# First full version of the modulated-linear plus top-2-of-8 MoE FFN kernel: projection and routing, on-chip slot table, and a pipelined expert loop with row gather and scatter-add

A Trainium2 kernel in raw Bass, reviewed for correctness before it was run.

## The reference

~~~python
import numpy as np
import jax
import jax.numpy as jnp
def _softmax(x, axis=-1):
    return jax.nn.softmax(x, axis=axis)
def _gelu(x):
    return jax.nn.gelu(x, approximate=True)
def _silu(x):
    return jax.nn.silu(x)
def _sigmoid(x):
    return jax.nn.sigmoid(x)
def _layernorm(x, axis=-1, eps=1e-05):
    m = jnp.mean(x, axis=axis, keepdims=True)
    v = jnp.var(x, axis=axis, keepdims=True)
    return (x - m) / jnp.sqrt(v + eps)
def _scatter_add(tgt, idx, src, axis=0):
    return tgt.at[idx].add(src)
def _segment_sum(src, seg, n):
    return jax.ops.segment_sum(src, seg, n)
kernel_name = 'mk_adaln_ffn_d1_seqx_r4_ede8f9'
def setup_inputs(seed: int=0):
    np.random.seed(seed)
    _w = jnp.asarray
    def _rec_inputs():
        import jax
        import jax.numpy as jnp
        _rk = jax.random.key(seed)
        x = -0.000125 + 0.9999 * jax.random.normal(jax.random.fold_in(_rk, 1), (32, 256, 256), jnp.float32)
        _lenS = 256 - jax.random.randint(jax.random.fold_in(_rk, 7), (32,), 0, max(1, 256 // 4) + 1, jnp.int32)
        _lenS2 = 256 - jax.random.randint(jax.random.fold_in(_rk, 8), (32,), 0, max(1, 256 // 4) + 1, jnp.int32)
        cond_1024 = 0.00513981 + 1.0024 * jax.random.normal(jax.random.fold_in(_rk, 11), (32, 256), jnp.float32)
        return (x, cond_1024)
    x, cond_1024 = _rec_inputs()
    def _L0_cond_setup():
        import jax, jax.numpy as jnp
        import numpy as np
        IN_FEATURES = 256
        OUT_FEATURES = 256
        BATCH = 32
        SEQ = 256
        EPS = 1e-08
        key = jax.random.key(seed)
        k1, k2, k3 = jax.random.split(key, 3)
        Efou = jax.random.normal(k1, (BATCH, SEQ, IN_FEATURES), dtype=jnp.float32)
        y = jax.random.normal(k2, (BATCH, IN_FEATURES), dtype=jnp.float32)
        weight = jax.random.normal(k3, (IN_FEATURES, OUT_FEATURES), dtype=jnp.float32)
        return {'Efou': Efou, 'y': y, 'weight': weight}
    _L0_cond_all = _L0_cond_setup()
    _L0_cond_in = {k: v for k, v in _L0_cond_all.items() if k in ('weight',)}
    del _L0_cond_all
    def _L0_ffn_setup():
        import jax, jax.numpy as jnp
        import numpy as np
        B, S, D = (4, 512, 256)
        EXP = 4
        H = EXP * D
        E = 8
        TOP_K = 2
        key = jax.random.key(seed)
        ks = jax.random.split(key, 8)
        scale1 = 1.0 / np.sqrt(D)
        scale2 = 1.0 / np.sqrt(H)
        x = jax.random.normal(ks[0], (B, S, D), dtype=jnp.float32)
        W1 = jax.random.uniform(ks[1], (E, D, H), jnp.float32, -scale1, scale1)
        b1 = jax.random.uniform(ks[2], (E, H), jnp.float32, -scale1, scale1)
        W2 = jax.random.uniform(ks[3], (E, H, D), jnp.float32, -scale2, scale2)
        b2 = jax.random.uniform(ks[4], (E, D), jnp.float32, -scale2, scale2)
        Wr = jax.random.uniform(ks[5], (D, E), jnp.float32, -scale1, scale1)
        br = jax.random.uniform(ks[6], (E,), jnp.float32, -scale1, scale1)
        return {'input_emb': x, 'W1': W1, 'b1': b1, 'W2': W2, 'b2': b2, 'Wr': Wr, 'br': br}
    _L0_ffn_all = _L0_ffn_setup()
    _L0_ffn_in = {k: v for k, v in _L0_ffn_all.items() if k in ('W1', 'b1', 'W2', 'b2', 'Wr', 'br')}
    del _L0_ffn_all
    return {'x': x, 'cond_1024': cond_1024, 'L0_cond_weight': _L0_cond_in['weight'], 'L0_ffn_W1': _L0_ffn_in['W1'], 'L0_ffn_b1': _L0_ffn_in['b1'], 'L0_ffn_W2': _L0_ffn_in['W2'], 'L0_ffn_b2': _L0_ffn_in['b2'], 'L0_ffn_Wr': _L0_ffn_in['Wr'], 'L0_ffn_br': _L0_ffn_in['br']}
def reference(x, cond_1024, L0_cond_weight, L0_ffn_W1, L0_ffn_b1, L0_ffn_W2, L0_ffn_b2, L0_ffn_Wr, L0_ffn_br):
    import jax
    import jax.numpy as jnp
    def _L0_cond_ref(Efou, y, weight):
        import jax, jax.numpy as jnp
        import numpy as np
        IN_FEATURES = 256
        OUT_FEATURES = 256
        BATCH = 32
        SEQ = 256
        EPS = 1e-08
        scale = 1.0 / np.sqrt(np.float32(weight.shape[0]))
        ys = y * scale
        d = jax.lax.rsqrt(jnp.einsum('bi,io->bo', ys * ys, weight * weight) + EPS)
        out = jnp.einsum('bsi,io->bso', Efou * ys[:, None, :], weight) * d[:, None, :]
        return out
    def _L0_ffn_ref(input_emb, W1, b1, W2, b2, Wr, br):
        import jax, jax.numpy as jnp
        import numpy as np
        B, S, D = (4, 512, 256)
        EXP = 4
        H = EXP * D
        E = 8
        TOP_K = 2
        logits = jnp.einsum('bsd,de->bse', input_emb, Wr) + br
        route_w = jax.nn.softmax(logits, axis=-1)
        _, topk_idx = jax.lax.top_k(route_w, TOP_K)
        mask = jax.nn.one_hot(topk_idx, E, dtype=route_w.dtype).sum(-2)
        routed = route_w * mask
        routed = routed / routed.sum(axis=-1, keepdims=True)
        h = jax.nn.relu(jnp.einsum('bsd,edh->ebsh', input_emb, W1) + b1[:, None, None, :])
        expert_out = jnp.einsum('ebsh,ehd->ebsd', h, W2) + b2[:, None, None, :]
        return jnp.einsum('bse,ebsd->bsd', routed, expert_out)
    x = x + _L0_ffn_ref(_L0_cond_ref(x, cond_1024, L0_cond_weight), L0_ffn_W1, L0_ffn_b1, L0_ffn_W2, L0_ffn_b2, L0_ffn_Wr, L0_ffn_br)
    return x
_drawn_inputs = setup_inputs
def setup_inputs(seed=0):
    import zlib
    import numpy as np
    out = dict(_drawn_inputs(seed))
    spreads = {}
    factors = {'L0_ffn_b1': 5.447, 'L0_ffn_b2': 4.419}
    for name, (base, spread) in spreads.items():
        noise = np.random.default_rng([zlib.crc32(name.encode()), seed]).standard_normal(out[name].shape)
        drawn = base * np.exp(spread * noise) if base else spread * noise
        out[name] = jnp.asarray(drawn.astype(out[name].dtype))
    for name, factor in factors.items():
        out[name] = (out[name] * factor).astype(out[name].dtype)
    return out
~~~

## The kernel

A first version; none has passed the check yet.

The kernel computes the demodulated projection and the router logits with split fp32r matmuls, then picks two experts per token. It sorts the token-expert pairs into 384-row blocks of one expert each by means of one-hot matmuls. A dynamic loop over the blocks gathers rows of z, runs both FFN products with hi/lo splits, scales by the routing weight and scatter-adds onto a copy of x. SBUF is saved by letting the buffers of the projection, the table and the expert loop share addresses, with hand-placed semaphores between five engines.

~~~python
import concourse.bass as bass
from concourse import mybir
from contextlib import ExitStack
def bass_adaln_moe_ffn(
    nc: bass.Bass,
    x: bass.AP,
    xT: bass.AP,
    condT: bass.AP,
    w: bass.AP,
    wT: bass.AP,
    wr: bass.AP,
    br: bass.AP,
    experts: bass.AP,
    b1: bass.AP,
    b2: bass.AP,
    out: bass.AP,
):
    f32 = mybir.dt.float32
    f32r = mybir.dt.float32r
    bf16 = mybir.dt.bfloat16
    i32 = mybir.dt.int32
    ALU = mybir.AluOpType
    ACT = mybir.ActivationFunctionType
    AX = mybir.AxisListType
    ds = bass.ds
    P = 128
    T, D = x.shape
    DC = D // P
    B = condT.shape[2]
    S = T // B
    ST = S // P
    NT = T // P
    E = br.shape[0]
    HC = b1.shape[2]
    NQ = experts.shape[1]
    CQ = HC // NQ
    QW = experts.shape[3]
    W1Q = DC * CQ * P
    TOPK = 2
    Q = (out.shape[0] - T) // P
    TB = Q * P
    MAXB = (TOPK * T + E * (TB - 1)) // TB
    NSC = MAXB * Q
    NJ = -(-T // TB)
    ZW = D + E
    EPS = 1e-8
    LAG = 2
    NHP = 2
    NHX = 4
    U = 4
    XG = 2
    IP = 8
    z_rows = nc.dram_tensor("z_rows", (T + TB, ZW), f32, kind="Internal").ap()
    d_rows = nc.dram_tensor("d_rows", (B, ZW), f32, kind="Internal").ap()
    ctx = ExitStack()
    with ctx:
        def sb(name, shape, dt, stack=ctx):
            return stack.enter_context(nc.sbuf_tensor(name, shape, dt))
        def sem(name):
            return ctx.enter_context(nc.semaphore(name))
        idx_all = sb("idx_all", [P, NSC + Q], i32)
        block_expert = sb("block_expert", [P, MAXB + 1], i32)
        n_blocks = sb("n_blocks", [P, 2], i32)
        b1_all = sb("b1_all", [P, E, HC], f32)
        b2_all = sb("b2_all", [P, E, D], f32)
        ident = sb("ident", [P, P], f32)
        zero = sb("zero", [P, ZW], f32)
        raw = [sb(f"raw{k}", [P, QW], f32) for k in range(NQ)]
        cond_sb = sb("cond_sb", [P, DC, B], f32)
        ys = sb("ys", [P, DC, B], f32)
        ys2 = sb("ys2", [P, DC, B], f32)
        w_sb = sb("w_sb", [P, DC, D], f32)
        wT_sb = sb("wT_sb", [P, DC, D], f32)
        w2_sb = sb("w2_sb", [P, DC, D], f32)
        wr_sb = sb("wr_sb", [P, DC, E], f32)
        v = sb("v", [P, DC, B], f32)
        root = sb("root", [P, DC, B], f32)
        rough = sb("rough", [P, DC, B], f32)
        fix = sb("fix", [P, DC, B], f32)
        dT = sb("dT", [P, DC, B], f32)
        dwr = sb("dwr", [P, DC, B, E], f32)
        m_all = sb("m_all", [P, 2, DC, B * E], f32r)
        d_sb = sb("d_sb", [B, ZW], f32)
        br_rep = sb("br_rep", [P, E], f32)
        logit = sb("logit", [P, NT, E], f32)
        prob = sb("prob", [P, NT, E], f32)
        tie = sb("tie", [P, NT, E], f32)
        first = sb("first", [P, NT, E], f32)
        second = sb("second", [P, NT, E], f32)
        top = sb("top", [P, NT], f32)
        top2 = sb("top2", [P, NT], f32)
        prefer = sb("prefer", [P, E], f32)
        chosen = sb("chosen", [P, NT * E], bf16)
        before = sb("before", [P, P], bf16)
        ones_bf = sb("ones_bf", [P, P], bf16)
        ones = sb("ones", [P, E * NT], f32)
        per_tile = sb("per_tile", [P, E * NT], f32)
        seen = sb("seen", [P, E * NT], f32)
        start_e = sb("start_e", [P, E], f32)
        count_e = sb("count_e", [P, E], f32)
        nb_e = sb("nb_e", [P, E], f32)
        nb_end = sb("nb_end", [P, E], f32)
        shift_e = sb("shift_e", [P, E], f32)
        steps = sb("steps", [P, NJ], f32)
        more = sb("more", [P, E, NJ], f32)
        blocks = sb("blocks", [P, MAXB + 1], f32)
        past = sb("past", [P, MAXB + 1, E], f32)
        ended = sb("ended", [P, MAXB + 1], f32)
        slot = sb("slot", [P, NT, TOPK], f32)
        slot_i = sb("slot_i", [P, NT * TOPK], i32)
        row_i = sb("row_i", [P, NT * TOPK], i32)
        col_i = sb("col_i", [P, NT * TOPK], i32)
        slot_col = sb("slot_col", [P, NT * TOPK], f32)
        slot_row = sb("slot_row", [P, NT * TOPK], f32)
        token = sb("token", [P, NT], f32)
        code = sb("code", [P, NT], f32)
        iota_row = sb("iota_row", [P, P], f32)
        iota_col = sb("iota_col", [P, NSC], f32)
        zero_r = sb("zero_r", [P, NSC], f32r)
        spare = sb("spare", [P, NSC + Q], f32)
        is_free = sb("is_free", [P, NSC], f32)
        over = sb("over", [P, NSC], f32)
        stage_a = ExitStack()
        d_rep = sb("d_rep", [P, B, ZW], f32, stage_a)
        x_buf = sb("x_buf", [P, U // XG, DC, XG * S], f32, stage_a)
        x_hi = [sb(f"x_hi{u}", [P, DC, S], f32r, stage_a) for u in range(2)]
        x_lo = [sb(f"x_lo{u}", [P, DC, S], f32r, stage_a) for u in range(2)]
        w_m = [sb(f"w_m{u}", [P, 2, DC, ZW], f32r, stage_a) for u in range(2)]
        z_all = sb("z_all", [P, NT, ZW], f32, stage_a)
        stage_a.close()
        stage_r = ExitStack()
        row_hot = [sb(f"row_hot{g}", [P, IP, P], f32r, stage_r) for g in range(2)]
        col_hot = [sb(f"col_hot{g}", [P, IP, NSC], f32r, stage_r) for g in range(2)]
        stage_r.close()
        stage_b = ExitStack()
        w_hi = [sb(f"w_hi{k}", [P, QW], f32r, stage_b) for k in range(NQ)]
        w_lo = [sb(f"w_lo{k}", [P, QW], f32r, stage_b) for k in range(NQ)]
        h = [sb(f"h{i}", [P, TB], f32, stage_b) for i in range(NHP)]
        h_hi = [sb(f"h_hi{i}", [P, TB], f32r, stage_b) for i in range(NHX)]
        h_lo = [sb(f"h_lo{i}", [P, TB], f32r, stage_b) for i in range(NHX)]
        z_row = sb("z_row", [P, Q, ZW], f32, stage_b)
        z_hi = sb("z_hi", [P, DC, TB], f32r, stage_b)
        z_lo = sb("z_lo", [P, DC, TB], f32r, stage_b)
        y = sb("y", [P, Q, D], f32, stage_b)
        b2_r = sb("b2_r", [P, Q, D], f32, stage_b)
        r_next = sb("r_next", [P, Q], f32, stage_b)
        r_cur = sb("r_cur", [P, Q], f32, stage_b)
        idx_get = sb("idx_get", [P, Q], i32, stage_b)
        idx_put = sb("idx_put", [P, Q], i32, stage_b)
        stage_b.close()
        psum = ctx.enter_context(nc.psum_tensor("psum", [P, 8, 512], f32))
        bank = [psum[:, i, :] for i in range(8)]
        d_ps, dr_ps = bank[0], bank[1]
        m_ps = [bank[2 + c] for c in range(DC)]
        z_ps = [psum[:, 4 + ST * u:4 + ST * (u + 1), 0:ZW] for u in range(2)]
        rank_ps, total_ps, table_ps = bank[0], bank[1], bank[2]
        h_ps = [bank[i] for i in range(NHP)]
        y_ps = [bank[NHP + q] for q in range(Q)]
        zt_ps = [bank[NHP + Q + c] for c in range(DC)]
        s_in = sem("s_in")
        s_bias = sem("s_bias")
        s_const = sem("s_const")
        s_ys = sem("s_ys")
        s_sum = sem("s_sum")
        s_v = sem("s_v")
        s_root = sem("s_root")
        s_d = sem("s_d")
        s_dr = sem("s_dr")
        s_m = sem("s_m")
        s_drow = sem("s_drow")
        s_dst = sem("s_dst")
        s_drep = sem("s_drep")
        s_w = sem("s_w")
        s_x = [sem(f"s_x{g}") for g in range(U // XG)]
        s_xhi = sem("s_xhi")
        s_xlo = sem("s_xlo")
        s_wm = sem("s_wm")
        s_zps = sem("s_zps")
        s_z = sem("s_z")
        s_soft = sem("s_soft")
        s_exp = sem("s_exp")
        s_routed = sem("s_routed")
        s_zst = sem("s_zst")
        s_init = sem("s_init")
        s_chosen = sem("s_chosen")
        s_rank = sem("s_rank")
        s_place = sem("s_place")
        s_hot = sem("s_hot")
        s_tab = sem("s_tab")
        s_dec = sem("s_dec")
        s_idx = sem("s_idx")
        s_raw = [sem(f"s_raw{k}") for k in range(NQ)]
        s_whi = sem("s_whi")
        s_wlo = sem("s_wlo")
        s_idxg = sem("s_idxg")
        s_idxp = sem("s_idxp")
        s_get = sem("s_get")
        s_put = sem("s_put")
        s_zt = sem("s_zt")
        s_zhi = sem("s_zhi")
        s_zlo = sem("s_zlo")
        s_rnext = sem("s_rnext")
        s_rcur = sem("s_rcur")
        s_b2r = sem("s_b2r")
        s_h1 = sem("s_h1")
        s_relu = sem("s_relu")
        s_hhi = sem("s_hhi")
        s_hlo = sem("s_hlo")
        s_h2 = sem("s_h2")
        s_y = sem("s_y")
        N_CONST = 16
        N_INPUTS = 4
        N_BIAS = 3
        N_IDX = 4
        def blocks_of(eng):
            eng.wait_ge(s_idx, N_IDX)
            return eng.value_load(n_blocks[0:1, 0:1], min_val=2, max_val=MAXB)
        def last_of(eng):
            return eng.value_load(n_blocks[0:1, 1:2], min_val=1, max_val=MAXB - 1)
        def expert_of(eng, b):
            return eng.value_load(block_expert[0:1, ds(b, 1)], min_val=0, max_val=E - 1)
        block = ctx.enter_context(nc.Block())
        @block.sync
        def _(sp):
            sp.dma_start(cond_sb[:], condT).then_inc(s_in, 16)
            sp.dma_start(w_sb[:], w.rearrange("(c p) o -> p c o", p=P)).then_inc(s_in, 16)
            sp.dma_start(wT_sb[:], wT.rearrange("(c p) i -> p c i", p=P)).then_inc(s_in, 16)
            sp.dma_start(wr_sb[:], wr.rearrange("(c p) e -> p c e", p=P)).then_inc(s_in, 16)
            for g in range(U // XG):
                sp.dma_start(x_buf[:, g], xT[:, :, g * XG * S:(g + 1) * XG * S]).then_inc(s_x[g], 16)
            sp.wait_ge(s_drow, 2)
            sp.dma_start(d_rows, d_sb[:]).then_inc(s_dst, 16)
            sp.wait_ge(s_dst, 16)
            sp.dma_start(d_rep[:].rearrange("p b z -> p (b z)"),
                         d_rows.rearrange("(a b) z -> a (b z)", a=1).to_broadcast([P, B * ZW])).then_inc(s_drep, 16)
            with sp.Fori(1, B // U) as i:
                for g in range(U // XG):
                    sp.wait_ge(s_xlo, ((i - 1) * U + (g + 1) * XG) * DC)
                    sp.dma_start(x_buf[:, g], xT[:, :, ds((i * U + g * XG) * S, XG * S)]).then_inc(s_x[g], 16)
            sp.dma_start(b1_all[:], b1).then_inc(s_bias, 16)
            sp.dma_start(br_rep[:], br.rearrange("(a e) -> a e", a=1).to_broadcast([P, E])).then_inc(s_bias, 16)
            sp.dma_start(b2_all[:].rearrange("p e d -> p (e d)"),
                         b2.rearrange("(a e) d -> a (e d)", a=1).to_broadcast([P, E * D])).then_inc(s_bias, 16)
            sp.dma_start(out[0:T, :], x).then_inc(s_init, 16)
            sp.wait_ge(s_const, N_CONST)
            for q in range(Q):
                sp.dma_start(out[T + q * P:T + (q + 1) * P, :], zero[:, 0:D]).then_inc(s_init, 16)
                sp.dma_start(z_rows[T + q * P:T + (q + 1) * P, :], zero[:]).then_inc(s_zst, 16)
            sp.wait_ge(s_routed, 1)
            sp.dma_start(z_rows[0:T, :].rearrange("(n p) z -> p n z", p=P), z_all[:]).then_inc(s_zst, 16)
            n = blocks_of(sp)
            def load_weights(b, k, e):
                sp.dma_start(raw[k][:], experts[ds(e, 1), k].rearrange("a p n -> (a p) n")).then_inc(s_raw[k], 16)
            e = expert_of(sp, 0)
            for k in range(NQ):
                load_weights(0, k, e)
            with sp.Fori(0, n) as b:
                e = expert_of(sp, b + 1)
                for k in range(NQ):
                    sp.wait_ge(s_wlo, b * NQ + k + 1)
                    load_weights(b + 1, k, e)
            sp.wait_ge(s_init, (1 + Q) * 16)
        @block.gpsimd
        def _(pool):
            exact = dict(allow_small_or_imprecise_dtypes=True)
            pool.memset(ident[:], 0.0).then_inc(s_const, 1)
            pool.memset(before[:], 0.0).then_inc(s_const, 1)
            pool.memset(ones_bf[:], 1.0).then_inc(s_const, 1)
            pool.memset(ones[:], 1.0).then_inc(s_const, 1)
            pool.memset(zero[:], 0.0).then_inc(s_const, 1)
            pool.memset(zero_r[:].bitcast(f32), 0.0).then_inc(s_const, 1)
            pool.memset(d_sb[:], 1.0).then_inc(s_const, 1)
            pool.wait_ge(s_const, 7)
            pool.affine_select(out=ident[:], in_=ident[:], compare_op=ALU.not_equal, fill=1.0, base=0,
                               pattern=[[-1, P]], channel_multiplier=1).then_inc(s_const, 1)
            pool.affine_select(out=before[:], in_=before[:], compare_op=ALU.is_ge, fill=1.0, base=0,
                               pattern=[[-1, P]], channel_multiplier=1).then_inc(s_const, 1)
            pool.iota(prefer[:], pattern=[[-1, E]], base=E, channel_multiplier=0, **exact).then_inc(s_const, 1)
            pool.iota(steps[:], pattern=[[TB, NJ]], base=0, channel_multiplier=0, **exact).then_inc(s_const, 1)
            pool.iota(blocks[:], pattern=[[1, MAXB + 1]], base=0, channel_multiplier=0, **exact).then_inc(s_const, 1)
            pool.iota(iota_row[:], pattern=[[1, P]], base=0, channel_multiplier=0, **exact).then_inc(s_const, 1)
            pool.iota(iota_col[:], pattern=[[1, NSC]], base=0, channel_multiplier=0, **exact).then_inc(s_const, 1)
            pool.iota(token[:], pattern=[[P, NT]], base=-(T // 2), channel_multiplier=1, **exact).then_inc(s_const, 1)
            pool.iota(spare[:].rearrange("p (b q) -> p b q", q=Q), pattern=[[0, MAXB + 1], [P, Q]],
                      base=T // 2, channel_multiplier=1, **exact).then_inc(s_const, 1)
            n = blocks_of(pool)
            def gather(b, once, value):
                pool.tensor_copy(idx_get[:], idx_all[:, ds(b * Q, Q)]).then_inc(s_idxg, 1)
                pool.wait_ge(once, value)
                pool.wait_ge(s_idxg, b + 1)
                for q in range(Q):
                    pool.indirect_dma_start(
                        out=z_row[:, q, :], out_offset=None, in_=z_rows,
                        in_offset=bass.IndirectOffsetOnAxis(ap=idx_get[:, q:q + 1], axis=0)).then_inc(s_get, 16)
            def gather_next(b, once, value):
                pool.wait_ge(s_zt, b + 1)
                pool.wait_ge(s_rnext, b + 1)
                gather(b + 1, once, value)
            def scatter_add(b):
                pool.tensor_copy(idx_put[:], idx_all[:, ds(b * Q, Q)]).then_inc(s_idxp, 1)
                pool.wait_ge(s_init, (1 + Q) * 16)
                pool.wait_ge(s_idxp, b + 1)
                for q in range(Q):
                    pool.indirect_dma_start(
                        out=out, out_offset=bass.IndirectOffsetOnAxis(ap=idx_put[:, q:q + 1], axis=0),
                        in_=y[:, q, :], in_offset=None, compute_op=ALU.add).then_inc(s_put, 16)
            rows_stored = (s_zst, (1 + Q) * 16)
            gather(0, *rows_stored)
            gather_next(0, *rows_stored)
            with pool.Fori(1, n) as b:
                gather_next(b, s_routed, 1)
                pool.wait_ge(s_y, b * Q)
                pool.wait_ge(s_put, (b - 1) * (16 * Q))
                scatter_add(b - 1)
            last = last_of(pool)
            pool.wait_ge(s_y, (last + 1) * Q)
            pool.wait_ge(s_put, last * (16 * Q))
            scatter_add(last)
            for k in range(NQ):
                pool.wait_ge(s_raw[k], (last + 2) * 16)
            pool.wait_ge(s_put, (last + 1) * (16 * Q))
        @block.scalar
        def _(act):
            act.wait_ge(s_v, 1)
            act.activation(root[:], v[:], ACT.Sqrt).then_inc(s_root, 1)
            def x_hi_of(u, i, b):
                if u % XG == 0:
                    act.wait_ge(s_x[u // XG], (i + 1) * 16)
                for c in range(DC):
                    act.activation(x_hi[u % 2][:, c, :], x_buf[:, u // XG, c, (u % XG) * S:(u % XG + 1) * S],
                                   ACT.Copy, scale=ys[:, c, ds(b, 1)]).then_inc(s_xhi, 1)
            act.wait_ge(s_ys, 1)
            for u in range(U):
                if u >= 2:
                    act.wait_ge(s_zps, u - 1)
                x_hi_of(u, 0, u)
            with act.Fori(1, B // U) as i:
                for u in range(U):
                    act.wait_ge(s_zps, i * U + u - 1)
                    x_hi_of(u, i, i * U + u)
            act.wait_ge(s_soft, 3)
            act.activation(prob[:], logit[:], ACT.Exp).then_inc(s_exp, 1)
            n = blocks_of(act)
            act.wait_ge(s_bias, N_BIAS * 16)
            def weights_hi(b, k, fresh):
                act.wait_ge(s_raw[k], b * 16 + 16)
                if not fresh:
                    act.wait_ge(s_h2, (b - 1) * HC + (k + 1) * CQ)
                act.activation(w_hi[k][:], raw[k][:], ACT.Copy).then_inc(s_whi, 1)
            def z_hi_of(b, fresh):
                act.wait_ge(s_zt, b + 1)
                if not fresh:
                    act.wait_ge(s_h1, b * HC)
                for c in range(DC):
                    act.activation(z_hi[:, c, :], zt_ps[c][:, 0:TB], ACT.Copy).then_inc(s_zhi, 1)
            def block_of_act(b, fresh):
                e = expert_of(act, b)
                for c in range(HC):
                    act.wait_ge(s_h1, b * HC + c + 1)
                    if not (fresh and c < NHP):
                        act.wait_ge(s_hlo, b * HC + c + 1 - NHP)
                    act.activation(h[c % NHP][:], h_ps[c % NHP][:, 0:TB], ACT.Relu,
                                   bias=b1_all[:, ds(e, 1), c]).then_inc(s_relu, 1)
                    if c == 0:
                        weights_hi(b, 2, fresh)
                    if c == 1:
                        act.wait_ge(s_rcur, b + 1)
                        for q in range(Q):
                            act.activation(b2_r[:, q, :], b2_all[:, ds(e, 1), :].rearrange("p a d -> p (a d)"),
                                           ACT.Copy, scale=r_cur[:, q:q + 1]).then_inc(s_b2r, 1)
                    if c == 2:
                        weights_hi(b, 3, fresh)
                    if c == 4:
                        weights_hi(b + 1, 0, False)
                    if c == 6:
                        weights_hi(b + 1, 1, False)
                z_hi_of(b + 1, False)
            weights_hi(0, 0, True)
            weights_hi(0, 1, True)
            z_hi_of(0, True)
            block_of_act(0, True)
            with act.Fori(1, n) as b:
                block_of_act(b, False)
        @block.vector
        def _(dve):
            done = {}
            def step(ins, s):
                done[s.name] = done.get(s.name, 0) + 1
                ins.then_inc(s, 1)
                dve.wait_ge(s, done[s.name])
            dve.wait_ge(s_in, N_INPUTS * 16)
            step(dve.tensor_scalar(ys[:], cond_sb[:], float(D) ** -0.5, None, ALU.mult), s_ys)
            dve.tensor_tensor(out=ys2[:], in0=ys[:], in1=ys[:], op=ALU.mult).then_inc(s_ys, 1)
            dve.tensor_tensor(out=w2_sb[:], in0=w_sb[:], in1=w_sb[:], op=ALU.mult).then_inc(s_ys, 1)
            for c in range(DC):
                for u in range(2):
                    dve.tensor_copy(w_m[u][:, 0, c, 0:D], w_sb[:, c, :]).then_inc(s_w, 1)
            dve.wait_ge(s_w, 2 * DC)
            for c in range(DC):
                for u in range(2):
                    dve.tensor_tensor(out=w_m[u][:, 1, c, 0:D], in0=w_sb[:, c, :],
                                      in1=w_m[u][:, 0, c, 0:D].bitcast(f32), op=ALU.subtract).then_inc(s_w, 1)
            dve.wait_ge(s_sum, 1)
            step(dve.tensor_scalar(v[:], d_ps[:, 0:DC * B].rearrange("p (c b) -> p c b", c=DC), EPS, None, ALU.add), s_v)
            dve.wait_ge(s_root, 1)
            step(dve.reciprocal(rough[:], root[:]), s_d)
            step(dve.tensor_tensor(out=fix[:], in0=rough[:], in1=rough[:], op=ALU.mult), s_d)
            step(dve.tensor_tensor(out=fix[:], in0=fix[:], in1=v[:], op=ALU.mult), s_d)
            step(dve.tensor_scalar(fix[:], fix[:], -0.5, 1.5, ALU.mult, ALU.add), s_d)
            step(dve.tensor_tensor(out=dT[:], in0=fix[:], in1=rough[:], op=ALU.mult), s_d)
            dve.tensor_tensor(out=dwr[:], in0=dT[:].unsqueeze(3).to_broadcast([P, DC, B, E]),
                              in1=wr_sb[:].unsqueeze(2).to_broadcast([P, DC, B, E]), op=ALU.mult).then_inc(s_d, 1)
            dve.wait_ge(s_dr, 1)
            dve.wait_ge(s_const, N_CONST)
            for c in range(DC):
                dve.tensor_copy(d_sb[:, c * P:(c + 1) * P], dr_ps[0:B, c * P:(c + 1) * P]).then_inc(s_drow, 1)
            dve.wait_ge(s_m, 1)
            for c in range(DC):
                dve.tensor_copy(m_all[:, 0, c, :], m_ps[c][:, 0:B * E]).then_inc(s_w, 1)
            dve.wait_ge(s_w, 5 * DC)
            for c in range(DC):
                dve.tensor_tensor(out=m_all[:, 1, c, :], in0=m_ps[c][:, 0:B * E],
                                  in1=m_all[:, 0, c, :].bitcast(f32), op=ALU.subtract).then_inc(s_w, 1)
            dve.wait_ge(s_w, 6 * DC)
            def router_columns(u, b):
                for c in range(DC):
                    dve.tensor_copy(w_m[u % 2][:, :, c, D:ZW], m_all[:, :, c, ds(b * E, E)]).then_inc(s_wm, 1)
            def x_lo_of(u, b):
                for c in range(DC):
                    dve.wait_ge(s_xhi, b * DC + c + 1)
                    dve.scalar_tensor_tensor(out=x_lo[u % 2][:, c, :],
                                             in0=x_buf[:, u // XG, c, (u % XG) * S:(u % XG + 1) * S],
                                             scalar=ys[:, c, ds(b, 1)], in1=x_hi[u % 2][:, c, :].bitcast(f32),
                                             op0=ALU.mult, op1=ALU.subtract).then_inc(s_xlo, 1)
            def z_of(u, b):
                dve.wait_ge(s_zps, b + 1)
                dve.tensor_tensor(out=z_all[:, ds(b * ST, ST), :], in0=z_ps[u % 2],
                                  in1=d_rep[:, ds(b, 1), :].to_broadcast([P, ST, ZW]), op=ALU.mult).then_inc(s_z, 1)
            router_columns(0, 0)
            x_lo_of(0, 0)
            router_columns(1, 1)
            x_lo_of(1, 1)
            dve.wait_ge(s_drep, 16)
            z_of(0, 0)
            for u in range(2, U):
                router_columns(u, u)
                x_lo_of(u, u)
                z_of(u - 1, u - 1)
            with dve.Fori(1, B // U) as i:
                for u in range(U):
                    b = i * U + u
                    router_columns(u, b)
                    x_lo_of(u, b)
                    z_of(u + 1, b - 1)
            z_of(1, B - 1)
            def over_e(a):
                return a[:].unsqueeze(2).to_broadcast([P, NT, E])
            dve.wait_ge(s_z, B)
            dve.wait_ge(s_bias, N_BIAS * 16)
            step(dve.tensor_tensor(out=logit[:], in0=z_all[:, :, D:ZW],
                                   in1=br_rep[:].unsqueeze(1).to_broadcast([P, NT, E]), op=ALU.add), s_soft)
            step(dve.tensor_reduce(top[:], logit[:], AX.X, ALU.max), s_soft)
            step(dve.tensor_tensor(out=logit[:], in0=logit[:], in1=over_e(top), op=ALU.subtract), s_soft)
            dve.wait_ge(s_exp, 1)
            step(dve.tensor_reduce(top[:], prob[:], AX.X, ALU.add), s_soft)
            step(dve.reciprocal(top2[:], top[:]), s_soft)
            step(dve.tensor_tensor(out=prob[:], in0=prob[:], in1=over_e(top2), op=ALU.mult), s_soft)
            for best, left in ((first, prob), (second, logit)):
                step(dve.tensor_reduce(top[:], left[:], AX.X, ALU.max), s_soft)
                step(dve.tensor_tensor(out=tie[:], in0=left[:], in1=over_e(top), op=ALU.is_equal), s_soft)
                step(dve.tensor_tensor(out=tie[:], in0=tie[:], in1=prefer[:].unsqueeze(1).to_broadcast([P, NT, E]),
                                       op=ALU.mult), s_soft)
                step(dve.tensor_reduce(top[:], tie[:], AX.X, ALU.max), s_soft)
                step(dve.tensor_tensor(out=best[:], in0=tie[:], in1=over_e(top), op=ALU.is_equal), s_soft)
                if best is first:
                    step(dve.scalar_tensor_tensor(out=logit[:], in0=first[:], scalar=-4.0, in1=prob[:],
                                                  op0=ALU.mult, op1=ALU.add), s_soft)
            step(dve.tensor_tensor(out=tie[:], in0=first[:], in1=second[:], op=ALU.add), s_soft)
            dve.tensor_copy(chosen[:].rearrange("p (n e) -> p n e", e=E), tie[:]).then_inc(s_chosen, 1)
            step(dve.tensor_tensor(out=prob[:], in0=prob[:], in1=tie[:], op=ALU.mult), s_soft)
            step(dve.tensor_reduce(top[:], prob[:], AX.X, ALU.add), s_soft)
            step(dve.reciprocal(top2[:], top[:]), s_soft)
            dve.tensor_tensor(out=z_all[:, :, D:ZW], in0=prob[:], in1=over_e(top2), op=ALU.mult).then_inc(s_routed, 1)
            dve.wait_ge(s_rank, 2)
            by_e = total_ps[:, 0:NT * E].rearrange("p (n e) -> p e n", e=E)
            step(dve.tensor_copy(per_tile[:].rearrange("p (e n) -> p e n", e=E), by_e), s_place)
            step(dve.tensor_tensor_scan(seen[:], ones[:], per_tile[:], 0.0, ALU.mult, ALU.add), s_place)
            seen_e = seen[:].rearrange("p (e n) -> p e n", e=E)
            last = seen_e[:, :, NT - 1]
            step(dve.tensor_tensor(out=per_tile[:], in0=seen[:], in1=per_tile[:], op=ALU.subtract), s_place)
            excl_e = per_tile[:].rearrange("p (e n) -> p e n", e=E)
            step(dve.tensor_copy(start_e[:], excl_e[:, :, 0]), s_place)
            step(dve.tensor_tensor(out=count_e[:], in0=last, in1=start_e[:], op=ALU.subtract), s_place)
            step(dve.tensor_tensor(out=more[:], in0=count_e[:].unsqueeze(2).to_broadcast([P, E, NJ]),
                                   in1=steps[:].unsqueeze(1).to_broadcast([P, E, NJ]), op=ALU.is_gt), s_place)
            step(dve.tensor_reduce(nb_e[:], more[:], AX.X, ALU.add), s_place)
            step(dve.tensor_tensor_scan(nb_end[:], ones[:, 0:E], nb_e[:], 0.0, ALU.mult, ALU.add), s_place)
            dve.tensor_copy(n_blocks[:, 0:1], nb_end[:, E - 1:E]).then_inc(s_idx, 1)
            dve.tensor_scalar(n_blocks[:, 1:2], nb_end[:, E - 1:E], -1.0, None, ALU.add).then_inc(s_idx, 1)
            step(dve.tensor_tensor(out=shift_e[:], in0=nb_end[:], in1=nb_e[:], op=ALU.subtract), s_place)
            step(dve.scalar_tensor_tensor(out=shift_e[:], in0=shift_e[:], scalar=float(TB), in1=start_e[:],
                                          op0=ALU.mult, op1=ALU.subtract), s_place)
            step(dve.tensor_tensor(out=seen_e, in0=excl_e, in1=shift_e[:].unsqueeze(2).to_broadcast([P, E, NT]),
                                   op=ALU.add), s_place)
            step(dve.tensor_tensor(out=logit[:], in0=rank_ps[:, 0:NT * E].rearrange("p (n e) -> p n e", e=E),
                                   in1=seen[:].rearrange("p (e n) -> p n e", e=E), op=ALU.add), s_place)
            for k, best in enumerate((first, second)):
                step(dve.tensor_tensor(out=tie[:], in0=best[:], in1=logit[:], op=ALU.mult), s_place)
                step(dve.tensor_reduce(slot[:, :, k], tie[:], AX.X, ALU.add), s_place)
            step(dve.tensor_copy(slot_i[:], slot[:].rearrange("p n k -> p (n k)")), s_place)
            step(dve.tensor_single_scalar(row_i[:], slot_i[:], P - 1, op=ALU.bitwise_and), s_place)
            step(dve.tensor_single_scalar(col_i[:], slot_i[:], P.bit_length() - 1, op=ALU.logical_shift_right), s_place)
            step(dve.tensor_copy(slot_row[:], row_i[:]), s_place)
            step(dve.tensor_copy(slot_col[:], col_i[:]), s_place)
            step(dve.tensor_scalar(code[:], token[:], 0.0, None, ALU.is_ge), s_place)
            step(dve.tensor_tensor(out=code[:], in0=code[:], in1=token[:], op=ALU.add), s_place)
            def one_hots(half, i):
                dve.tensor_tensor(out=row_hot[half][:],
                                  in0=iota_row[:].unsqueeze(1).to_broadcast([P, IP, P]),
                                  in1=slot_row[:, ds((i * 2 + half) * IP, IP)].unsqueeze(2).to_broadcast([P, IP, P]),
                                  op=ALU.is_equal)
                for j in range(IP):
                    pair = (i * 2 + half) * IP + j
                    tile = (i * 2 + half) * (IP // TOPK) + j // TOPK
                    ins = dve.tensor_scalar(col_hot[half][:, j, :], iota_col[:], slot_col[:, ds(pair, 1)],
                                            code[:, ds(tile, 1)], ALU.is_equal, ALU.mult)
                ins.then_inc(s_hot, 1)
            for half in range(2):
                one_hots(half, 0)
            step(dve.tensor_tensor(out=past[:], in0=blocks[:].unsqueeze(2).to_broadcast([P, MAXB + 1, E]),
                                   in1=nb_end[:].unsqueeze(1).to_broadcast([P, MAXB + 1, E]), op=ALU.is_ge), s_place)
            step(dve.tensor_reduce(ended[:], past[:], AX.X, ALU.add), s_place)
            step(dve.tensor_scalar(ended[:], ended[:], float(E - 1), None, ALU.min), s_place)
            dve.tensor_copy(block_expert[:], ended[:]).then_inc(s_idx, 1)
            with dve.Fori(1, NT * TOPK // (2 * IP)) as i:
                for half in range(2):
                    dve.wait_ge(s_tab, (i - 1) * 2 + half + 1)
                    one_hots(half, i)
            dve.wait_ge(s_tab, NT * TOPK // IP + 1)
            step(dve.tensor_scalar(over[:], table_ps[:, 0:NSC], 0.0, None, ALU.is_gt), s_dec)
            step(dve.tensor_scalar(is_free[:], table_ps[:, 0:NSC], 0.0, None, ALU.is_equal), s_dec)
            step(dve.tensor_tensor(out=over[:], in0=table_ps[:, 0:NSC], in1=over[:], op=ALU.subtract), s_dec)
            step(dve.tensor_tensor(out=is_free[:], in0=is_free[:], in1=spare[:, 0:NSC], op=ALU.mult), s_dec)
            step(dve.tensor_tensor(out=over[:], in0=over[:], in1=is_free[:], op=ALU.add), s_dec)
            step(dve.tensor_scalar(idx_all[:, 0:NSC], over[:], float(T // 2), None, ALU.add), s_dec)
            dve.tensor_scalar(idx_all[:, NSC:NSC + Q], spare[:, NSC:NSC + Q], float(T // 2), None,
                              ALU.add).then_inc(s_idx, 1)
            n = blocks_of(dve)
            def weights_lo(b, k):
                dve.wait_ge(s_whi, b * NQ + k + 1)
                dve.tensor_tensor(out=w_lo[k][:], in0=raw[k][:], in1=w_hi[k][:].bitcast(f32),
                                  op=ALU.subtract).then_inc(s_wlo, 1)
            def z_lo_of(b):
                for c in range(DC):
                    dve.wait_ge(s_zhi, b * DC + c + 1)
                    dve.tensor_tensor(out=z_lo[:, c, :], in0=zt_ps[c][:, 0:TB], in1=z_hi[:, c, :].bitcast(f32),
                                      op=ALU.subtract).then_inc(s_zlo, 1)
            def take_weights(b, fresh):
                e = expert_of(dve, b)
                dve.wait_ge(s_get, (b + 1) * (16 * Q))
                if not fresh:
                    dve.wait_ge(s_rcur, b)
                dve.tensor_copy(r_next[:], z_row[:, :, ds(e + D, 1)].rearrange("p q a -> p (q a)")).then_inc(s_rnext, 1)
            def y_of(b, fresh):
                dve.wait_ge(s_h2, (b + 1) * HC)
                dve.wait_ge(s_b2r, (b + 1) * Q)
                if not fresh:
                    dve.wait_ge(s_put, b * (16 * Q))
                for q in range(Q):
                    dve.scalar_tensor_tensor(out=y[:, q, :], in0=y_ps[q][:, 0:D], scalar=r_cur[:, q:q + 1],
                                             in1=b2_r[:, q, :], op0=ALU.mult, op1=ALU.add).then_inc(s_y, 1)
            def weights_of_block(b, fresh):
                dve.wait_ge(s_rnext, b + 1)
                if not fresh:
                    dve.wait_ge(s_y, b * Q)
                dve.tensor_copy(r_cur[:], r_next[:]).then_inc(s_rcur, 1)
            def block_of_dve(b, fresh, first_y):
                for c in range(HC):
                    i = c % NHX
                    dve.wait_ge(s_relu, b * HC + c + 1)
                    if not (fresh and c < NHX):
                        dve.wait_ge(s_h2, b * HC + c + 1 - NHX)
                    dve.tensor_copy(h_hi[i][:], h[c % NHP][:]).then_inc(s_hhi, 1)
                    dve.wait_ge(s_hhi, b * HC + c + 1)
                    dve.tensor_tensor(out=h_lo[i][:], in0=h[c % NHP][:], in1=h_hi[i][:].bitcast(f32),
                                      op=ALU.subtract).then_inc(s_hlo, 1)
                    if c == 0:
                        weights_lo(b, 2)
                        if not fresh:
                            y_of(b - 1, first_y)
                        weights_of_block(b, fresh)
                    if c == 2:
                        weights_lo(b, 3)
                    if c == 4:
                        weights_lo(b + 1, 0)
                    if c == 6:
                        weights_lo(b + 1, 1)
                        take_weights(b + 1, False)
                z_lo_of(b + 1)
            weights_lo(0, 0)
            weights_lo(0, 1)
            take_weights(0, True)
            z_lo_of(0)
            block_of_dve(0, True, False)
            with dve.Fori(1, n) as b:
                block_of_dve(b, False, False)
            y_of(last_of(dve), False)
        @block.tensor
        def _(pe):
            pe.wait_ge(s_ys, 3)
            for oc in range(DC):
                for c in range(DC):
                    ins = pe.matmul(d_ps[:, oc * B:(oc + 1) * B], w2_sb[:, c, oc * P:(oc + 1) * P], ys2[:, c, :],
                                    start=(c == 0), stop=(c == DC - 1))
            ins.then_inc(s_sum, 1)
            pe.wait_ge(s_d, 5)
            pe.wait_ge(s_const, N_CONST)
            for c in range(DC):
                ins = pe.transpose(dr_ps[0:B, c * P:(c + 1) * P], dT[:, c, :], ident[:])
            ins.then_inc(s_dr, 1)
            pe.wait_ge(s_d, 6)
            for ic in range(DC):
                for c in range(DC):
                    ins = pe.matmul(m_ps[ic][:, 0:B * E], wT_sb[:, c, ic * P:(ic + 1) * P],
                                    dwr[:, c, :, :].rearrange("p b e -> p (b e)"), start=(c == 0), stop=(c == DC - 1))
            ins.then_inc(s_m, 1)
            def project(u, b):
                pe.wait_ge(s_xlo, (b + 1) * DC)
                pe.wait_ge(s_wm, (b + 1) * DC)
                for j in range(ST):
                    t = slice(j * P, (j + 1) * P)
                    for c in range(DC):
                        zp = z_ps[u % 2][:, j, :]
                        pe.matmul(zp, x_hi[u % 2][:, c, t], w_m[u % 2][:, 0, c, :], start=(c == 0), stop=False)
                        pe.matmul(zp, x_hi[u % 2][:, c, t], w_m[u % 2][:, 1, c, :], start=False, stop=False)
                        ins = pe.matmul(zp, x_lo[u % 2][:, c, t], w_m[u % 2][:, 0, c, :], start=False,
                                        stop=(c == DC - 1))
                ins.then_inc(s_zps, 1)
            pe.wait_ge(s_w, 6 * DC)
            for u in range(U):
                if u >= 2:
                    pe.wait_ge(s_z, u - 1)
                project(u, u)
            with pe.Fori(1, B // U) as i:
                for u in range(U):
                    pe.wait_ge(s_z, i * U + u - 1)
                    project(u, i * U + u)
            pe.wait_ge(s_chosen, 1)
            pe.matmul(rank_ps[:, 0:NT * E], before[:], chosen[:], start=True, stop=True).then_inc(s_rank, 1)
            pe.matmul(total_ps[:, 0:NT * E], ones_bf[:], chosen[:], start=True, stop=True).then_inc(s_rank, 1)
            def into_table(half, i):
                pe.wait_ge(s_hot, i * 2 + half + 1)
                for j in range(IP):
                    ins = pe.matmul(table_ps[:, 0:NSC], row_hot[half][:, j, :], col_hot[half][:, j, :],
                                    start=False, stop=False)
                ins.then_inc(s_tab, 1)
            pe.matmul(table_ps[:, 0:NSC], zero_r[:, 0:P], zero_r[:], start=True, stop=False)
            with pe.Fori(0, NT * TOPK // (2 * IP)) as i:
                for half in range(2):
                    into_table(half, i)
            pe.matmul(table_ps[:, 0:NSC], zero_r[:, 0:P], zero_r[:], start=False, stop=True).then_inc(s_tab, 1)
            n = blocks_of(pe)
            def transpose_z(b):
                pe.wait_ge(s_get, (b + 1) * (16 * Q))
                for c in range(DC):
                    for q in range(Q):
                        ins = pe.transpose(zt_ps[c][:, q * P:(q + 1) * P], z_row[:, q, c * P:(c + 1) * P], ident[:])
                ins.then_inc(s_zt, 1)
            def w1(part, c, dc):
                o = dc * CQ * P + (c % CQ) * P
                return part[c // CQ][:, o:o + P]
            def w2(part, c):
                o = W1Q + (c % CQ) * D
                return part[c // CQ][:, o:o + D]
            def first_product(b, c, fresh):
                if c % CQ == 0:
                    pe.wait_ge(s_wlo, b * NQ + c // CQ + 1)
                if c == 0:
                    pe.wait_ge(s_zlo, (b + 1) * DC)
                if not (fresh and c < NHP):
                    pe.wait_ge(s_relu, b * HC + c + 1 - NHP)
                hp = h_ps[c % NHP][:, 0:TB]
                for dc in range(DC):
                    pe.matmul(hp, w1(w_hi, c, dc), z_hi[:, dc, :], start=(dc == 0), stop=False)
                    pe.matmul(hp, w1(w_hi, c, dc), z_lo[:, dc, :], start=False, stop=False)
                    ins = pe.matmul(hp, w1(w_lo, c, dc), z_hi[:, dc, :], start=False, stop=(dc == DC - 1))
                ins.then_inc(s_h1, 1)
            def second_product(b, c, fresh):
                pe.wait_ge(s_hlo, b * HC + c + 1)
                if c == 0 and not fresh:
                    pe.wait_ge(s_y, b * Q)
                for q in range(Q):
                    hi = h_hi[c % NHX][:, q * P:(q + 1) * P]
                    lo = h_lo[c % NHX][:, q * P:(q + 1) * P]
                    yp = y_ps[q][:, 0:D]
                    pe.matmul(yp, hi, w2(w_hi, c), start=(c == 0), stop=False)
                    pe.matmul(yp, hi, w2(w_lo, c), start=False, stop=False)
                    ins = pe.matmul(yp, lo, w2(w_hi, c), start=False, stop=(c == HC - 1))
                ins.then_inc(s_h2, 1)
            def block_of_pe(b, fresh):
                for c in range(HC):
                    if c == HC - 1:
                        transpose_z(b + 1)
                    first_product(b, c, fresh)
                    if c >= LAG:
                        second_product(b, c - LAG, fresh)
                for c in range(HC - LAG, HC):
                    second_product(b, c, fresh)
            transpose_z(0)
            block_of_pe(0, True)
            with pe.Fori(1, n) as b:
                block_of_pe(b, False)
def kernel(**inputs):
    import numpy as _np
    import concourse.bacc as _bacc
    from concourse import mybir as _mybir
    from concourse.bass_utils import run_bass_kernel_spmd as _run
    P = 128
    Q = 3
    a = {k: _np.asarray(v) for k, v in inputs.items()}
    x = a["x"]
    B, S, D = x.shape
    w = a["L0_cond_weight"]
    W1, W2 = a["L0_ffn_W1"], a["L0_ffn_W2"]
    E, _, H = W1.shape
    HC, DC, NQ = H // P, D // P, 4
    q1 = W1.reshape(E, DC, P, NQ, H // NQ).transpose(0, 3, 2, 1, 4).reshape(E, NQ, P, -1)
    q2 = W2.reshape(E, NQ, HC // NQ, P, D).transpose(0, 1, 3, 2, 4).reshape(E, NQ, P, -1)
    arrays = {
        "x": x.reshape(B * S, D),
        "xT": x.reshape(B * S, DC, P).transpose(2, 1, 0),
        "condT": a["cond_1024"].reshape(B, DC, P).transpose(2, 1, 0),
        "w": w,
        "wT": w.T,
        "wr": a["L0_ffn_Wr"],
        "br": a["L0_ffn_br"],
        "experts": _np.concatenate([q1, q2], axis=3),
        "b1": a["L0_ffn_b1"].reshape(E, HC, P).transpose(2, 0, 1),
        "b2": a["L0_ffn_b2"],
    }
    arrays = {f"in_{k}": _np.ascontiguousarray(v) for k, v in arrays.items()}
    nc = _bacc.Bacc("TRN2", target_bir_lowering=False, num_devices=1)
    args = [nc.dram_tensor(k, v.shape, _mybir.dt.from_np(v.dtype), kind="ExternalInput").ap()
            for k, v in arrays.items()]
    out = nc.dram_tensor("out", (B * S + Q * P, D), _mybir.dt.from_np(x.dtype), kind="ExternalOutput").ap()
    bass_adaln_moe_ffn(nc, *args, out)
    r = _run(nc, [arrays], core_ids=[0])
    return r.results[0]["out"][:B * S].reshape(B, S, D)
~~~

## The check

The check is the build for the chip, then a run in the instruction-level simulator with its race detector on. The run must end, and the outputs must be finite and agree with the reference within bounds. The ways it can end:

A. it passes
B. a data race: two accesses to the same memory (SBUF, PSUM or DRAM) that nothing orders, a PSUM bank conflict among them
C. a semaphore race: a wait that different increments can meet, or an increment or clear that is not ordered with a wait and can change what the wait sees
D. deadlock or hang: instructions wait on each other for ever, whether the build finds the cycle, the simulator stops, or the run times out
E. NaN or inf turns up in an output or on the way
F. wrong values: finite, but they differ from the reference by more than the check allows
G. a read of memory that was never written or still holds another tile's data, or an access out of bounds
H. the build refuses the kernel: no space, an operand or instruction that the hardware rules do not allow, or a check of the builder such as low-precision accumulation
I. the chip stops the program with an error

## The review, before the run

Sizes: T=8192, D=256, B=32, NT=64, E=8, HC=8, TB=384, MAXB=50, NSC=150, ZW=264.

**Space.** The persistent tensors take about 71.3 KB per partition and stage A takes 126,208 bytes. The sum is about 197.5 KB, under the roughly 208 KiB that the Trainium skill's SBUF page gives as usable.

**Shared addresses (riskiest).** `stage_a`, `stage_r` and `stage_b` are each closed before the next opens, so all three start at one base.
- Stage A: `d_rep` 0–33792, `x_buf` to 41984, `x_hi` to 46080, `x_lo` to 50176, `w_m` to 58624, `z_all` 58624–126208.
- Stage B: `w_hi` to 16384, `w_lo` to 32768, `h` to 35840, `h_hi` to 41984, `h_lo` to 48128, `z_row` to 51296, `z_hi`/`z_lo` to 57440, `y` to 60512, `b2_r` to 63584, then `r_next`, `r_cur`, `idx_get`, `idx_put`.
- The end of `y`, all of `b2_r` and the four small tensors therefore lie inside `z_all`.

`z_all` is last read by the sync queue's DMA into `z_rows[0:T, :]`. It is issued after `s_routed` and signals `s_zst`; only Pool waits for `s_zst`.
- `r_next`, `r_cur`, `b2_r` and `y` are written after `s_get`, which follows Pool's `s_zst` wait. Safe.
- `idx_put` is written after the same wait in Pool's program order. Safe.
- `idx_get` is not. `gather` begins with `pool.tensor_copy(idx_get[:], ...)`, and `pool.wait_ge(once, value)`, which carries `rows_stored`, comes after it.
- For `gather(0, ...)` the only earlier ordering is `s_idx >= 4`. That comes from DVE and traces back to PE and ACT, never to completion of the store.

So a Pool write at about byte 63.6K, inside token tile 4 of `z_all`, is unordered against a DMA reading those bytes. The wait protects the DRAM rows but not the reused SBUF. The store will often have finished first, because the table loop takes tens of microseconds, so values may come out right. An ordering-based detector still reports it.

The other overlaps close. `w_hi`/`w_lo` over `row_hot`, `col_hot` and `d_rep` follow `s_idx` 4, which follows `s_tab` 17. `h` to `z_lo` lie over buffers whose readers finished before `s_z` = 32.

**Counts.** `s_const` is 7+2+7=16. `s_w` reaches 12=6·DC. `s_tab` is 16+1. `s_idx` is 4. `s_get` and `s_put` are 48 per block and are waited on at full totals. `s_raw` reaches (n+1)·16, matching `(last + 2) * 16`. Each `s_x` reload follows `s_xlo`.

**Expert loop.** `h_ps` reuse waits on `s_relu`, `h` on `s_hlo`, `h_hi`/`h_lo` on `s_h2`, `y_ps` on `s_y`, and `zt_ps` on `s_zlo` through `first_product`. `w_hi` reuse waits for `(b-1)*HC+(k+1)*CQ`. The prefetch of block n stays inside 153 index columns and 51 expert entries. PE needs `gather(b+1)` at c=7 of block b; Pool needs only `s_zt` and `s_rnext` of block b. No cycle.

**PSUM.** The loop uses banks 0–1 (h), 2–4 (y) and 5–6 (transposes). ACT reads bank 5 before DVE does. The table opens with one `start=True` and then accumulates. No conflict found.

**Indices.** `code` never equals zero and its magnitude is at most 4096, so the centring suits fp32r. Free slots of one block map to distinct spare rows. Tokens inside one block are distinct, so the three concurrent scatter-adds touch different rows, unless the detector treats an indirect destination as all of `out`.

**Numerics and layout.** The expert weight offsets (512 and 256 strides), the `b1` layout, the Newton step on the reciprocal root, the tie-break and the renormalisation match the reference. Spare rows give weight 0.

**Build doubts.** `zero_r` is cleared through a `bitcast(f32)` and then feeds an fp32r matmul. Three `rearrange` calls merge a size-one dynamic dimension. Both are plausible but unproven.

Least trusted place: the first three lines of `gather`, on the first call.

Chances: A 0.20, B 0.62, C 0.02, D 0.03, E 0.01, F 0.03, G 0.02, H 0.06, I 0.01

Forecast: B

## The result

The version failed with a data race.

~~~text
RaceCondition: Single-core race (core 0)
WRITE(idx_get) without proper synchronization with prior op READ(z_all) that updates s_zst to 64, but this WRITE only waited on s_zst >= 0. The prior op is SDMA packets on HWDGE queue of SP (qSPDynamicHW) engines 0,1,2,3,4,5,6,7,8,9,10,11,12,13,14,15 (#32 on engine 0).
Prior Instruction I-109 :  SP DMACopy wait:S[s_routed]>=1 out=[dt.float32@z_rows_set:[[264, 128], [33792, 64], [1, 264]]] in=[dt.float32@z_all_set:[[16896, 128], [264, 64], [1, 264]]] queue=qSPDynamicHW mode=Copy oob_is_err=True cce_op=AluOpType.bypass single_packet=False ant_dge_precooked=True  update:S[s_zst]+=16
Current Instruction I-239 :  PL TensorCopy out=[dt.int32@idx_get_set:[[3, 128], [1, 3]]] in=[dt.int32@idx_all_set:[[153, 128], [1, 3]]]  update:S[s_idxg]++1
  Fil
~~~

## The repair

A later version passed the same check. Against the failing version:

~~~diff
--- before.py
+++ after.py
@@ -60,6 +60,8 @@
             return ctx.enter_context(nc.semaphore(name))
         idx_all = sb("idx_all", [P, NSC + Q], i32)
         block_expert = sb("block_expert", [P, MAXB + 1], i32)
+        idx_get = sb("idx_get", [P, Q], i32)
+        idx_put = sb("idx_put", [P, Q], i32)
         n_blocks = sb("n_blocks", [P, 2], i32)
         b1_all = sb("b1_all", [P, E, HC], f32)
         b2_all = sb("b2_all", [P, E, D], f32)
@@ -145,8 +147,6 @@
         b2_r = sb("b2_r", [P, Q, D], f32, stage_b)
         r_next = sb("r_next", [P, Q], f32, stage_b)
         r_cur = sb("r_cur", [P, Q], f32, stage_b)
-        idx_get = sb("idx_get", [P, Q], i32, stage_b)
-        idx_put = sb("idx_put", [P, Q], i32, stage_b)
         stage_b.close()
         psum = ctx.enter_context(nc.psum_tensor("psum", [P, 8, 512], f32))
         bank = [psum[:, i, :] for i in range(8)]
@@ -192,6 +192,7 @@
         s_raw = [sem(f"s_raw{k}") for k in range(NQ)]
         s_whi = sem("s_whi")
         s_wlo = sem("s_wlo")
+        s_idxg0 = sem("s_idxg0")
         s_idxg = sem("s_idxg")
         s_idxp = sem("s_idxp")
         s_get = sem("s_get")
@@ -284,18 +285,17 @@
             pool.iota(spare[:].rearrange("p (b q) -> p b q", q=Q), pattern=[[0, MAXB + 1], [P, Q]],
                       base=T // 2, channel_multiplier=1, **exact).then_inc(s_const, 1)
             n = blocks_of(pool)
-            def gather(b, once, value):
-                pool.tensor_copy(idx_get[:], idx_all[:, ds(b * Q, Q)]).then_inc(s_idxg, 1)
-                pool.wait_ge(once, value)
-                pool.wait_ge(s_idxg, b + 1)
+            def gather(b, copied, count, constant):
+                pool.tensor_copy(idx_get[:], idx_all[:, ds(b * Q, Q)]).then_inc(copied, 1)
+                pool.wait_ge(*constant)
+                pool.wait_ge(copied, count)
                 for q in range(Q):
                     pool.indirect_dma_start(
                         out=z_row[:, q, :], out_offset=None, in_=z_rows,
                         in_offset=bass.IndirectOffsetOnAxis(ap=idx_get[:, q:q + 1], axis=0)).then_inc(s_get, 16)
-            def gather_next(b, once, value):
+            def row_free(b):
                 pool.wait_ge(s_zt, b + 1)
                 pool.wait_ge(s_rnext, b + 1)
-                gather(b + 1, once, value)
             def scatter_add(b):
                 pool.tensor_copy(idx_put[:], idx_all[:, ds(b * Q, Q)]).then_inc(s_idxp, 1)
                 pool.wait_ge(s_init, (1 + Q) * 16)
@@ -305,10 +305,12 @@
                         out=out, out_offset=bass.IndirectOffsetOnAxis(ap=idx_put[:, q:q + 1], axis=0),
                         in_=y[:, q, :], in_offset=None, compute_op=ALU.add).then_inc(s_put, 16)
             rows_stored = (s_zst, (1 + Q) * 16)
-            gather(0, *rows_stored)
-            gather_next(0, *rows_stored)
+            gather(0, s_idxg0, 1, rows_stored)
+            row_free(0)
+            gather(1, s_idxg0, 2, rows_stored)
             with pool.Fori(1, n) as b:
-                gather_next(b, s_routed, 1)
+                row_free(b)
+                gather(b + 1, s_idxg, b, (s_routed, 1))
                 pool.wait_ge(s_y, b * Q)
                 pool.wait_ge(s_put, (b - 1) * (16 * Q))
                 scatter_add(b - 1)
~~~

## Which parts matter

Each of these was run through the same check:

- only the part of the repair at lines 63 to 63 (from `n_blocks = sb("n_blocks", [P, 2], i32)`) of the failing version: was refused by the build ("ValueError: Tensor name 'idx_get' already used (TensorDebugInfo(tensor_name='idx_get', format='NC', shape=VecI64([128, 3]))) /   line 748, in kernel: bass_adaln_moe_ffn(nc, *args, out) /   line 150, in bass_adaln_moe_ffn: idx_get = sb("idx_get", [P, Q], i32, stage_b)")
- only the part of the repair at lines 195 to 195 (from `s_idxg = sem("s_idxg")`) of the failing version: failed with a data race, as before
- the repair without its part at lines 148 to 149 (from `idx_get = sb("idx_get", [P, Q], i32, stage_b)`) of the failing version: was refused by the build ("ValueError: Tensor name 'idx_get' already used (TensorDebugInfo(tensor_name='idx_get', format='NC', shape=VecI64([128, 3]))) /   line 750, in kernel: bass_adaln_moe_ffn(nc, *args, out) /   line 150, in bass_adaln_moe_ffn: idx_get = sb("idx_get", [P, Q], i32, stage_b)")

## Why

**The lines.** `stage_a`, `stage_r` and `stage_b` are each opened and closed in turn, so their tensors start at one base address. From the declared shapes, `z_all` covers bytes 58,624 to 126,208 of that region. In the failing version `idx_get = sb("idx_get", [P, Q], i32, stage_b)` falls near byte 63,600, whatever small padding is added. That is inside token tile 4 of `z_all` in every partition.

**The reader.** The sync engine issues `sp.dma_start(z_rows[0:T, :].rearrange("(n p) z -> p n z", p=P), z_all[:]).then_inc(s_zst, 16)` after `sp.wait_ge(s_routed, 1)`. Three zero-row stores also add 16 each to `s_zst`. The semaphore reaches (1 + 3) · 16 = 64 once all four have landed, which is the 64 in the message.

**The writer.** Pool runs `n = blocks_of(pool)`, which waits for `s_idx >= 4`, and then `gather(0, *rows_stored)`. The first line of `gather` is `pool.tensor_copy(idx_get[:], idx_all[:, ds(b * Q, Q)])`. Only the next line is `pool.wait_ge(once, value)`, which carries `s_zst` and 64.

DVE makes all four `s_idx` increments, and nothing before them waits for the store. At the copy Pool has therefore waited on `s_zst >= 0`, exactly as the tool prints. The wait was placed for the DRAM rows that the gather reads. It comes too late for the SBUF bytes that the copy overwrites.

**What removes it.** The cure is the move of `idx_get` out of `stage_b` into the persistent tensors. It is two pieces of the diff: the new declaration beside `block_expert` and the removal of the old one. The bytes are then no longer shared with `z_all`, so this copy and the store no longer conflict. This removes the cause rather than silencing the check.

The runs cannot separate the two pieces. The new declaration alone, and the repair without the removal, were both refused because the name `idx_get` was already used.

**What does not.** The declaration of `s_idxg0` alone left the race as before. As an unused semaphore it could do nothing else.

The rewritten `gather`, `row_free` and the separate counters still place the copy before the constant wait. They do not order it against the store. Their counts match the old ones in effect: 1 and 2 on `s_idxg0` for the first two gathers, then `b` on `s_idxg` from trip 1.

Moving `idx_put` is not needed for this message. Its first write follows Pool's earlier wait for `s_zst` in program order.

**Not settled.** No run shows the move of `idx_get` by itself, without the semaphore split and the `idx_put` move. Whether the check would have raised something further there is open.

A smaller repair by the code would keep the shared address and put `pool.wait_ge(once, value)` before the `tensor_copy` (not run).

## On a chip

The fault is real on a chip, because no semaphore holds the Pool copy until the store has read `z_all`. If the copy came first, integer indices would be stored into three columns of the z rows of token tile 4, and wrong values would follow without an error. This rests on the code, and on the Trainium skill's page "DMA: Bandwidth & Descriptors", which makes the full completion count the sign that a transfer is done; how often the copy would win is not shown.

## The review in hindsight

The forecast was right, and it named the same pair of accesses as the tool. The deciding step was to lay out stage A and stage B in bytes and ask what last reads each shared range. It then read `gather` line by line: "`gather` begins with `pool.tensor_copy(idx_get[:], ...)`, and `pool.wait_ge(once, value)`, which carries `rows_stored`, comes after it."

It also cleared `idx_put`, `r_next`, `r_cur`, `b2_r` and `y` by tracing them to the same wait. The passing version keeps all but `idx_put` over `z_all`, which agrees with that.

One remark was thinly supported: "The store will often have finished first, because the table loop takes tens of microseconds". The store moves 128 · 67,584 bytes, about 8.65 MB. That is itself about 24 µs at the skill's HBM limit of about 358 GB/s, and the same queue carries the copy of `x` to `out` ahead of it. No margin was worked out. The forecast did not depend on it.

The open doubts about the `bitcast` clear, the `rearrange` of a dynamic dimension and the concurrent scatter-adds are closed, as far as this check goes, by the repaired version, which keeps all three and passes.

## What to carry to other kernels

When buffers of successive phases share addresses, lay out the byte ranges and find, for every first write of the new phase, the old phase's reads and writes of those bytes on every engine and queue, outgoing DMAs included. A wait protects nothing that comes before it in that engine's order, so a wait placed for a DRAM dependency does not cover a small setup copy written one line earlier. Small index tensors cost a few bytes per partition, and keeping them out of the shared region removes this overlap, though not the ordering that their own reuse needs.
